# A change to a kernel

A Trainium2 kernel in raw Bass. Each change is traced through the code before it is run; then its result is given, and at the end why.

## The inputs

From the reference program:

~~~python
kernel_name = 'mk_xattn_ffn_d1_seqx_r8_9eff33'
~~~

The reference program's inputs, by name, type and shape:

~~~text
x: float32 [4, 256, 256]
ctx_512: float32 [4, 256, 64]
L0_xattn_W0: float32 [8, 64, 32]
L0_xattn_a_self0: float32 [8, 32]
L0_xattn_a_neigh0: float32 [8, 32]
L0_xattn_b0: float32 [8, 32]
L0_xattn_W1: float32 [8, 256, 32]
L0_xattn_a_self1: float32 [8, 32]
L0_xattn_a_neigh1: float32 [8, 32]
L0_xattn_b1: float32 [8, 32]
L0_ffn_attn_norm_w: float32 [256]
L0_ffn_q_w: float32 [2048, 256]
L0_ffn_k_w: float32 [512, 256]
L0_ffn_v_w: float32 [512, 256]
L0_ffn_o_w: float32 [256, 2048]
L0_ffn_q_norm_w: float32 [128]
L0_ffn_k_norm_w: float32 [128]
L0_ffn_ffn_norm_w: float32 [256]
L0_ffn_gate_w: float32 [8, 256]
L0_ffn_wg: float32 [8, 176, 256]
L0_ffn_wu: float32 [8, 176, 256]
L0_ffn_wd: float32 [8, 256, 176]
~~~

## The kernel

This version passes the check below. Parts that the changes do not touch are left out, as marked.

~~~python
import concourse.bass as bass
from concourse import mybir
from contextlib import ExitStack
import numpy as np
F32 = mybir.dt.float32
I32 = mybir.dt.int32
BF16 = mybir.dt.bfloat16
ALU = mybir.AluOpType
ACT = mybir.ActivationFunctionType
AX = mybir.AxisListType
P = 128
B, N, D = 4, 256, 256
T = N // P
KT = D // P
F_IN = 64
H, FO = 8, 32
FE = FO + 1
NP = 3
KZ = NP * 2 * H
HQ, HKV, HD = 16, 4, 128
G = HQ // HKV
E, I = 8, 176
EI = E * I
JT = EI // P
NU = 2 * T * 2
QU = (HQ + HKV) // G * T
LN_EPS, RMS_EPS = 1e-5, 1e-6
SCALE = float(HD) ** -0.5
MASKED = -1e30
MAGIC = 0x5F3759DF
C_ID = 0
C_CAUSAL = C_ID + P
C_COS = C_CAUSAL + P
C_SIN = C_COS + T * HD
C_PICK = C_SIN + T * HD
C_ONE = C_PICK + H
C_SELF = C_ONE + H
C_NEIGH = C_SELF + 1
C_TRI = C_NEIGH + 1
C_END = C_TRI + E * E
def constants():
    c = np.zeros((P, C_END), np.float32)
    c[:, C_ID:C_ID + P] = np.eye(P)
    c[:, C_CAUSAL:C_CAUSAL + P] = np.where(np.arange(P)[None, :] > np.arange(P)[:, None], MASKED, 0.0)
    freqs = (np.float32(1.0) / np.float32(1e6) ** (np.arange(0, HD, 2, dtype=np.float32) / np.float32(HD))).astype(np.float32)
    angle = np.outer(np.arange(N, dtype=np.float32), freqs).astype(np.float32)
    cos, sin = np.cos(angle), np.sin(angle)
    for t in range(T):
        rows = slice(t * P, (t + 1) * P)
        c[:, C_COS + t * HD:C_COS + (t + 1) * HD] = np.concatenate([cos[rows], cos[rows]], 1)
        c[:, C_SIN + t * HD:C_SIN + (t + 1) * HD] = np.concatenate([-sin[rows], sin[rows]], 1)
    for p in range(NP):
        for h in range(H):
            self_row, neigh_row = p * 2 * H + h, p * 2 * H + H + h
            c[neigh_row, C_PICK + h] = 1.0
            c[self_row, C_ONE + h] = 1.0
            c[self_row, C_SELF] = 1.0
            c[neigh_row, C_NEIGH] = 1.0
    for e in range(E):
        c[:, C_TRI + e * E:C_TRI + e * E + e] = 1.0
    spread = np.tile(np.repeat(np.eye(E, dtype=np.float32), I, axis=1), (NP, 1))
    return c, spread
N_A, N_B, N_P = 39, 64, 36
STEPS = 48
TERMS_AT = (1, 22)
PARTS_AT = (2, 24)
PAIRS_AT = (3, 26)
UNIT_AT = ((5, 6, 7, 8, 9, 10, 11, 12), (28, 29, 30, 31, 32, 33, 34, 35))
SCORE_LAG, TRANS_LAG, PV_LAG = 1, 4, 5
ELU_LAG = 1
MASK_AT = (2, 3, 4)
OUT_AT = 20
LN2_AT = (44, 44, 46)
HN_AT = 47
QKV_AT = (1, 2, 3, 4, 5, 6, 7, 8, 9, 10, 11, 11)
TURN_AT = (6, 7, 8, 9, 10, 11, 11, 12, 13, 14)
SCORE_AT = (10, 11, 12, 13, 14, 15, 16, 17, 18, 19, 20, 21)
SUM_AT = (12, 13, 14, 15, 15, 16, 17, 18, 19, 20, 21, 22)
PROBT_AT = (14, 15, 16, 17, 18, 19, 20, 21, 21, 22, 23, 24)
AV_AT = (15, 17, 18, 20, 21, 22, 23, 25)
OPROJ_AT = (24, 25, 26, 27, 28, 29, 30, 31)
NORM2_AT = ((27, 29), (31, 32))
H2T_AT = (31, 34)
GATE_AT = (35,)
HALF_AT = (32, 33, 34, 34)
UPDOWN_AT = (36, 37, 38, 38, 39, 40, 40, 41, 42, 43, 44)
MIXING = ((0, 0, 0), (0, 1, 3), (3, 4, 6), (6, 7, 9), (9, 10, 12), (12, 13, 15), (15, 16, 16)) + ((16, 16, 16),) * (JT - 7)
MIXT_AT = (41, 41)
MIX_AT = (42, 42, 43, 43, 44, 45)
DOWN_AT = (44, 45, 46, 47)
O_PARTS = len(OPROJ_AT) // T
KINDS = (("qkv", QKV_AT), ("turn", TURN_AT), ("score", SCORE_AT), ("probT", PROBT_AT), ("av", AV_AT),
# ... lines 93 to 98 left out
def work(s):
    return [(kind, n) for kind, steps in KINDS for n, at in enumerate(steps) if at == s]
def use(s):
    w = [x for x in work(s) if x[0] not in ("oproj", "down", "updown")]
    w += [("updown", n) for n, at in enumerate(UPDOWN_AT) if at == s]
    w += [("oproj", n) for n, at in enumerate(OPROJ_AT[O_PARTS - 1::O_PARTS]) if at == s]
    w += [("down", n) for n, at in enumerate(DOWN_AT[-T:]) if at == s]
    return w
def units(l, a):
    return [k for k, at in enumerate(UNIT_AT[l]) if at == a]
def done(l, t):
    return UNIT_AT[l][NU // T * (t + 1) - 1] + PV_LAG
def summed(s):
    return [n for n, at in enumerate(SUM_AT) if at == s]
SLOW = [("score", n) for n in range(3 * HKV)] + [("updown", n) for n in range(JT) if n not in (2, 3)] + [("qkv", n) for n in range(5)]
SLOW_BANKS, QUICK_BANKS = 2, 3
BANKS = SLOW_BANKS + QUICK_BANKS
ORDER = [w for s in range(STEPS) for w in work(s)]
PLACE, FILLS = {}, {}
# ... lines 118 to 124 left out
def block_program(nc, x, ctxT, w0, w1, gat_rows, norm_cols, qk_rows, wqkv, wo, wgate, wgu, wd, consts, spread, out):
    ctx = ExitStack()
    with ctx:
        def sb(name, shape, dt=F32):
            return ctx.enter_context(nc.sbuf_tensor(name, shape, dt))
        def pb(name, shape, dt=F32):
            return ctx.enter_context(nc.psum_tensor(name, shape, dt))
        def sem(name):
            return ctx.enter_context(nc.semaphore(name))
        cst = sb("cst", [P, C_END])
        ident = cst[:, C_ID:C_ID + P]
        identb = sb("identb", [P, P], BF16)
        causal = sb("causal", [P, P], BF16)
        expert_rows = sb("expert_rows", [NP * E, EI], BF16)
        rows = sb("rows", [P, 6 * D])
        w0x = sb("w0x", [F_IN, D + 2 * H])
        w1x = sb("w1x", [P, KT, D + 2 * H])
        cols = sb("cols", [P, 2 * KT])
        qkw = sb("qkw", [P, 2 * HD])
        rope_c = sb("rope_c", [P, 2, T, HD])
        rope_s = sb("rope_s", [P, 2, T, HD])
        wqkv_sb = sb("wqkv_sb", [P, KT, (HQ + 2 * HKV) * HD])
        wo_sb = sb("wo_sb", [P, HQ, D])
        wgate_sb = sb("wgate_sb", [P, KT, E])
        wgu_sb = sb("wgu_sb", [P, 2, KT, EI])
        wd_sb = sb("wd_sb", [P, JT, D])
        xin = sb("xin", [P, T, D])
        cin = sb("cin", [F_IN, N])
        stats = sb("stats", [P, T, 6])
        mv = sb("mv", [P, T, 2])
        rs_v = sb("rs_v", [P, 2 * T])
        rs_y = sb("rs_y", [P, 2 * T])
        rs_a = sb("rs_a", [P, 2 * T])
        maskv = sb("maskv", [P, T, N])
        feat = sb("feat", [P, T, H, FE])
        sn_res = sb("sn_res", [P, T, 2 * H])
        parts = sb("parts", [P, T, NP, 2 * H], BF16)
        partsT = sb("partsT", [KZ, N], BF16)
        pair_l = sb("pair_l", [KZ, N], BF16)
        pair_r = sb("pair_r", [KZ, H, N], BF16)
        zs = sb("zs", [P, 2, 2 * N])
        lr = sb("lr", [P, 2, 2 * N])
        tt = sb("tt", [P, 3, 2, N])
        gmn = sb("gmn", [P, 3, 2])
        gpT = sb("gpT", [P, 3, 2, T, P])
        gsum = sb("gsum", [P, H])
        go = rows[:, 2 * D:4 * D].rearrange("p (t d) -> p t d", t=T)
        gex = sb("gex", [P, T, D])
        wprod = gex[:, 0, :]
        x1 = sb("x1", [P, T, D])
        hid = sb("hid", [P, T, D])
        hn = gex
        hT = sb("hT", [P, KT, N])
        gT = hT
        early = sb("early", [P, 6, G * HD])[:, :, :]
        raw, sq = early[:, 0:3, :], early[:, 3:6, :]
        v_sb = sb("v_sb", [P, T, HKV * HD])
        m1 = sb("m1", [P, 4, G * HD])
        m2 = sb("m2", [P, 4, G * HD])
        ssq = sb("ssq", [P, QU * G])
        rms = sb("rms", [P, QU * G])
        rms_a = sb("rms_a", [P, QU * G])
        h2_v = sb("h2_v", [P, T])
        h2_m = sb("h2_m", [P, T])
        h2_y = sb("h2_y", [P, T])
        h2_a = sb("h2_a", [P, T])
        qT = sb("qT", [P, HQ, N])
        kT = sb("kT", [P, HKV, N])
        smx = sb("smx", [P, 3 * HKV, G])
        sneg = sb("sneg", [P, 3 * HKV, G])
        ssum = sb("ssum", [P, 3 * HKV, G])
        srcp = sb("srcp", [P, 3 * HKV, G])
        prob = sb("prob", [P, 5, 2 * N])
        pT0 = sb("pT0", [P, G, P])
        pT1 = sb("pT1", [P, T, G, P])
        oT = qT
        late = m1[:, :, :].rearrange("p a (t d) -> p a t d", t=T)
        hid2, osum, h2n = late[:, 0], late[:, 1], late[:, 2]
        ss2 = sb("ss2", [P, T])
        tokT = late[:, 3]
        lg = sb("lg", [P, T, E])
        lmx = sb("lmx", [P, T])
        lex = sb("lex", [P, T, E])
        spare = pT0[:, :, :].rearrange("p h q -> p (h q)")
        cmp1 = spare[:, N:N + T * E * E].rearrange("p (t e j) -> p t e j", t=T, e=E)
        cmp2 = spare[:, N + T * E * E:N + 2 * T * E * E].rearrange("p (t e j) -> p t e j", t=T, e=E)
# ... lines 211 to 214 left out
        ga = spare[:, 0:N]
        ah = early.rearrange("p a c -> p (a c)")[:, 0:JT * N].rearrange("p (j n) -> p j n", j=JT)
        yo = rows[:, 0:T * D].rearrange("p (t d) -> p t d", t=T)
        spread_in = ah[0:NP * E, :, :].rearrange("p j n -> p (j n)")[:, 0:EI]
        zb = pb("zb", [P, 512])
        tb = pb("tb", [P, 512])
        ob = pb("ob", [P, 512])
        bank = [pb(f"bank{k}", [P, 512]) for k in range(BANKS)]
        in_cst, in_w0, in_gat, in_x, in_c = sem("in_cst"), sem("in_w0"), sem("in_gat"), sem("in_x"), sem("in_c")
        in_qkv, in_o, in_gu, in_d = sem("in_qkv"), sem("in_o"), sem("in_gu"), sem("in_d")
        out_free = sem("out_free")
        x_used, c_used = sem("x_used"), sem("c_used")
        setup_v, setup_done = sem("setup_v"), sem("setup_done")
        dve_a = sem("dve_a")
        z_full, z_free = sem("z_full"), sem("z_free")
# ... lines 230 to 233 left out
        pv_done, o_free = sem("pv_done"), sem("o_free")
        gout_ready, gexp_ready, gres_ready, hn_ready = sem("gout_ready"), sem("gexp_ready"), sem("gres_ready"), sem("hn_ready")
        ln_seed, pool_a, ln_ready, hid_ready = sem("ln_seed"), sem("pool_a"), sem("ln_ready"), sem("hid_ready")
        dve_b = sem("dve_b")
        full = [sem(f"full{k}") for k in range(BANKS)]
        free = [sem(f"free{k}") for k in range(BANKS)]
        raw_ready, m1_ready, m2_ready = sem("raw_ready"), sem("m1_ready"), sem("m2_ready")
        k_ready, seed_ready, rms_ready, pool_b = sem("k_ready"), sem("seed_ready"), sem("rms_ready"), sem("pool_b")
# ... lines 242 to 245 left out
        def z_value(b, l, n):
            return b * 2 * (NU + 1) + l * (NU + 1) + n + 1
        def t_value(b, l, n):
            return b * 2 * (NU + 3) + l * (NU + 3) + n + 1
        def unit(b, l, k):
            return b * 2 * NU + l * NU + k
        def rq(g, t, h, n=1):
            at = (2 + 2 * g + t) * G + h
            return rms[:, at:at + n]
        def filled(eng, b, w):
            k, i = PLACE[w]
            eng.wait_ge(full[k], b * FILLS[k] + i + 1)
        def emptied(eng, b, w):
            k, i = PLACE[w]
            eng.wait_ge(free[k], b * FILLS[k] + i + 2)
        def emptied_all(eng, b, ws):
            last = {}
            for w in ws:
                last[PLACE[w][0]] = w
            for w in last.values():
                emptied(eng, b, w)
        def bank_of(w):
            return bank[PLACE[w][0]]
        def full_of(w):
            return full[PLACE[w][0]]
        def free_of(w):
            return free[PLACE[w][0]]
        @block.sync
        def _(sp):
            sp.dma_start(w0x[:, 0:D], w0).then_inc(in_w0, 16)
            sp.dma_start(rows[:, 0:2 * D], gat_rows[:, 0:2 * D]).then_inc(in_w0, 16)
            sp.dma_start(cst[:, :], consts).then_inc(in_cst, 16)
            sp.dma_start(cin[:, :], ctxT[0]).then_inc(in_c, 16)
            sp.dma_start(xin[:, :, :], x[0].rearrange("(t p) d -> p t d", p=P)).then_inc(in_x, 16)
            sp.dma_start(rows[:, 2 * D:6 * D], gat_rows[:, 2 * D:6 * D]).then_inc(in_gat, 16)
            sp.dma_start(w1x[:, :, 0:D], w1.rearrange("(k p) n -> p k n", p=P)).then_inc(in_gat, 16)
            sp.dma_start(spread_in, spread).then_inc(in_gat, 16)
            sp.dma_start(cols[:, :], norm_cols).then_inc(in_gat, 16)
            sp.dma_start(qkw[:, :], qk_rows).then_inc(in_gat, 16)
            sp.dma_start(wqkv_sb[:, :, :], wqkv.rearrange("(k p) n -> p k n", p=P)).then_inc(in_qkv, 16)
            sp.dma_start(wo_sb[:, :, :], wo.rearrange("(h p) n -> p h n", p=P)).then_inc(in_o, 16)
            sp.dma_start(wgate_sb[:, :, :], wgate.rearrange("(k p) n -> p k n", p=P)).then_inc(in_gu, 16)
            for m in range(2):
                sp.dma_start(wgu_sb[:, m, :, :], wgu[m].rearrange("(k p) n -> p k n", p=P)).then_inc(in_gu, 16)
            sp.dma_start(wd_sb[:, :, :], wd.rearrange("(j p) n -> p j n", p=P)).then_inc(in_d, 16)
            def load_inputs(b):
                sp.wait_ge(c_used, b)
                sp.dma_start(cin[:, :], ctxT[bass.ds(b, 1)].squeeze(0) if not isinstance(b, int) else ctxT[b]).then_inc(in_c, 16)
                sp.wait_ge(x_used, b)
                src = x[bass.ds(b, 1)].squeeze(0) if not isinstance(b, int) else x[b]
                sp.dma_start(xin[:, :, :], src.rearrange("(t p) d -> p t d", p=P)).then_inc(in_x, 16)
            def store(b):
                dst = out[bass.ds(b, 1)].squeeze(0) if not isinstance(b, int) else out[b]
                for t in range(T):
                    sp.wait_ge(y_ready, b * T + t + 1)
                    sp.dma_start(dst[t * P:(t + 1) * P, :], yo[:, t, :]).then_inc(out_free, 16)
            load_inputs(1)
            with sp.Fori(0, B - 2) as b:
                load_inputs(b + 2)
                store(b)
            store(B - 2)
            store(B - 1)
            sp.wait_ge(out_free, 16 * T * (B + 1))
        @block.tensor
        def _(pe):
            def gat(b, a):
                for l in range(2):
                    operands = [(cin, w0x)] if l == 0 else [(gT[:, k, :], w1x[:, k, :]) for k in range(KT)]
                    if a == TERMS_AT[l]:
                        if l == 0:
                            pe.wait_ge(in_c, (b + 1) * 16)
                        else:
                            pe.wait_ge(t_free, t_value(b, 0, NU + 2) + 1)
                            pe.nop(nofuse=True)
                        pe.wait_ge(t_free, t_value(b, l, 0))
                        for t in range(T):
# ... lines 322 to 324 left out
                        mm.then_inc(t_full, 1)
                    if a == PARTS_AT[l]:
                        pe.wait_ge(parts_ready, b * 2 + l + 1)
                        pe.wait_ge(t_free, t_value(b, l, 1))
                        pe.nop(nofuse=True)
                        for t in range(T):
                            mm = pe.transpose(tb[0:KZ, t * P // 2:(t + 1) * P // 2].bitcast(BF16),
                                              parts[:, t, :, :].rearrange("p a c -> p (a c)"), identb[:, :])
                        mm.then_inc(t_full, 1)
                        pe.wait_ge(z_free, z_value(b, l, 0))
# ... lines 335 to 339 left out
                    for k in units(l, a):
# ... lines 341 to 346 left out
                        pe.matmul(zb[:, :], pair_l[:, t * P:(t + 1) * P],
                                  pair_r[:, 2 * hp:2 * hp + 2, :].rearrange("k h m -> k (h m)"), start=True, stop=True)\
                          .then_inc(z_full, 1)
                    for k in units(l, a - TRANS_LAG):
# ... lines 351 to 368 left out
                if a in (OUT_AT, HN_AT):
# ... lines 370 to 374 left out
                    pe.wait_ge(t_free, t_value(b, l, NU + 2))
                    for k in range(KT):
                        for t in range(T):
                            mm = pe.transpose(tb[:, (k * T + t) * P:(k * T + t + 1) * P], gex[:, t, k * P:(k + 1) * P], ident)
                    mm.then_inc(t_full, 1)
            def experts_in(n, c0, c1):
                ps = bank_of(("updown", n))
                for m in range(2):
                    for k in range(KT):
                        mm = pe.matmul(ps[:, m * N + c0:m * N + c1], wgu_sb[:, m, k, n * P:(n + 1) * P], tokT[:, k, c0:c1],
                                       start=(k == 0), stop=(k == KT - 1))
                return mm
            def fill(b, w):
# ... lines 388 to 421 left out
                if kind in ("score", "av", "oproj", "gate", "updown", "mix", "down"):
                    pe.nop(nofuse=True)
                pe.wait_ge(free[bk], b * FILLS[bk] + turn + 1)
                if kind == "qkv":
                    c, t = (HKV, n) if n < 2 else (HKV + 1, n - 2) if n < 4 else divmod(n - 4, 2)
                    for k in range(KT):
                        mm = pe.matmul(ps[:, :], hT[:, k, t * P:(t + 1) * P], wqkv_sb[:, k, c * G * HD:(c + 1) * G * HD],
                                       start=(k == 0), stop=(k == KT - 1))
                elif kind == "turn":
                    for h in range(G):
                        src, dst = (slice(h * HD, (h + 1) * HD)), ps[:, h * P:(h + 1) * P]
                        if n < T:
                            mm = pe.transpose(dst, m1[:, n % 4, src], ident)
                        else:
                            pe.matmul(dst, m1[:, n % 4, src], ident, is_transpose=True, start=True, stop=False)
                            mm = pe.matmul(dst, m2[:, n % 4, src], ident, is_transpose=True, start=False, stop=True)
                elif kind == "score":
                    nk = P * (t + 1)
                    heads = range(G) if t == 0 else range(2 * (j - 1), 2 * (j - 1) + 2)
                    for i, h in enumerate(heads):
                        pe.matmul(ps[:, i * nk:(i + 1) * nk], qT[:, G * g + h, t * P:(t + 1) * P], kT[:, g, 0:nk],
                                  start=True, stop=False)
                        mm = pe.matmul(ps[:, (i + 1) * nk - P:(i + 1) * nk], identb[:, :], causal[:, :], start=False, stop=True)
                elif kind == "probT":
                    g, j = divmod(n, 3)
# ... lines 447 to 454 left out
                elif kind == "av":
                    if t == 0:
                        mm = pe.matmul(ps[:, :], v_sb[:, 0, g * HD:(g + 1) * HD], pT0[:, :, :].rearrange("p h q -> p (h q)"),
                                       start=True, stop=True)
                    else:
                        for m in range(T):
                            mm = pe.matmul(ps[:, :], v_sb[:, m, g * HD:(g + 1) * HD],
                                           pT1[:, m, :, :].rearrange("p h q -> p (h q)"), start=(m == 0), stop=(m == T - 1))
                elif kind == "h2T":
                    for k in range(KT):
                        mm = pe.transpose(ps[:, k * P:(k + 1) * P], h2n[:, n, k * P:(k + 1) * P], ident)
                elif kind == "gate":
                    for t in range(T):
                        for k in range(KT):
                            mm = pe.matmul(ps[:, t * E:(t + 1) * E], tokT[:, k, t * P:(t + 1) * P], wgate_sb[:, k, :],
                                           start=(k == 0), stop=(k == KT - 1))
                elif kind == "updown":
                    mm = experts_in(n, 0, P if n < len(HALF_AT) else N)
                elif kind == "mixT":
                    mm = pe.transpose(ps[0:NP * E, 0:P // 2].bitcast(BF16), mixp[:, n, :, :].rearrange("p a e -> p (a e)"), identb[:, :])
                elif kind == "mix":
                    for i, j in enumerate(range(2 * n, min(2 * n + 2, JT))):
                        mm = pe.matmul(ps[:, i * N:(i + 1) * N], expert_rows[:, j * P:(j + 1) * P], mixT[:, :], start=True, stop=True)
                if kind not in ("oproj", "down") and not (kind == "updown" and n < len(HALF_AT)):
                    mm.then_inc(full[bk], 1)
            def product(w, t, lhs, rhs, k0, k1, end):
                for k in range(k0, k1):
                    mm = pe.matmul(bank_of(w)[:, 0:D], lhs[:, k, t * P:(t + 1) * P], rhs[:, k, :], start=(k == 0), stop=(k == end - 1))
                if k1 == end:
                    mm.then_inc(full_of(w), 1)
            def long_products(b, s):
                for n in [n for n, at in enumerate(OPROJ_AT) if at == s]:
                    t, part = divmod(n, O_PARTS)
                    product(("oproj", t), t, oT, wo_sb, part * HQ // O_PARTS, (part + 1) * HQ // O_PARTS, HQ)
                for n in [n for n, at in enumerate(UPDOWN_AT[:len(HALF_AT)]) if at == s]:
                    emptied(pe, b, ("h2T", T - 1))
                    pe.nop(nofuse=True)
                    experts_in(n, P, N).then_inc(full_of(("updown", n)), 1)
                for n in [n for n, at in enumerate(DOWN_AT) if at == s]:
                    part, t = divmod(n, T)
                    if t == 0 and part == 1:
                        emptied_all(pe, b, [("mix", p) for p in range(3, (JT + 1) // 2)])
                    product(("down", t), t, ah, wd_sb, *((0, 6), (6, JT))[part], JT)
            pe.wait_ge(in_cst, 16)
            pe.wait_ge(setup_done, 1)
            for s in range(STEPS):
                if s == TERMS_AT[1]:
                    pe.wait_ge(setup_done, 2)
                gat(0, s)
            pe.wait_ge(setup_done, 3)
            pe.wait_ge(in_qkv, 16)
            pe.wait_ge(in_o, 16)
            pe.wait_ge(in_gu, 48)
            pe.wait_ge(in_d, 16)
            with pe.Fori(0, B - 1) as b:
                for s in range(STEPS):
                    gat(b + 1, s)
                    for w in work(s):
                        fill(b, w)
                    long_products(b, s)
            for s in range(STEPS):
                for w in work(s):
                    fill(B - 1, w)
                long_products(B - 1, s)
        @block.scalar
        def _(act):
            def gat(b, a):
                for l in range(2):
                    if a == PARTS_AT[l]:
                        act.wait_ge(z_full, z_value(b, l, 0))
                        act.activation(feat[:, :, :, 0:FO], zb[:, :].rearrange("p (t h o) -> p t h o", t=T, h=H), ACT.Copy)\
                           .then_inc(z_free, 1)
                    if a == PAIRS_AT[l]:
                        act.wait_ge(pair_l_ready, b * 2 + l + 1)
                        for h in range(H // 2):
                            ins = act.activation(pair_r[:, h, :], partsT[:, :], ACT.Identity, bias=cst[0:KZ, C_ONE + h:C_ONE + h + 1],
                                                 scale=cst[0:KZ, C_PICK + h:C_PICK + h + 1])
                            if h % 2:
                                ins.then_inc(pair_r0_ready, 1)
                    for k in units(l, a):
                        act.wait_ge(z_full, z_value(b, l, k + 1))
                        act.wait_ge(lrelu_done, unit(b, l, k) + 1)
                        act.activation(zs[:, k % 2, :], zb[:, :], ACT.Copy, scale=-1.0).then_inc(z_free, 1)
                    for k in units(l, a - TRANS_LAG):
                        act.wait_ge(t_full, t_value(b, l, k + 2))
                        if k >= 3:
                            act.wait_ge(pv_done, unit(b, l, k) - 2)
                        act.activation(gpT[:, k % 3, :, :, :].rearrange("p h m i -> p (h m i)"), tb[:, :], ACT.Exp).then_inc(t_free, 1)
                    for t in range(T):
                        if a == done(l, t) + ELU_LAG:
                            act.wait_ge(gout_ready, b * 2 * T + l * T + t + 1)
                            act.activation(gex[:, t, :], go[:, t, :], ACT.Exp).then_inc(gexp_ready, 1)
            def empty(b, w):
                kind, n = w
# ... lines 549 to 593 left out
            for s in range(STEPS):
                gat(0, s)
            act.wait_ge(setup_done, 3)
            with act.Fori(0, B - 1) as b:
                for s in range(STEPS):
# ... lines 599 to 605 left out
        def _(pool):
            links, links_a = [0], [0]
            def link(b, ins):
                links[0] += 1
                ins.then_inc(pool_b, 1)
                pool.wait_ge(pool_b, b * N_P + links[0])
            def link_a(b, ins):
                links_a[0] += 1
                ins.then_inc(pool_a, 1)
                pool.wait_ge(pool_a, b * 12 + links_a[0])
            def newton(link, b, y, a, v):
                link(b, pool.tensor_tensor(a, y, y, ALU.mult))
                link(b, pool.tensor_tensor(a, a, v, ALU.mult))
                pool.nop(nofuse=True)
                link(b, pool.tensor_scalar(a, a, -0.5, 1.5, ALU.mult, ALU.add))
                link(b, pool.tensor_tensor(y, y, a, ALU.mult))
            def gat(b, a):
                for l in range(2):
                    if a == PAIRS_AT[l]:
                        pool.wait_ge(pair_l_ready, b * 2 + l + 1)
                        pool.nop(nofuse=True)
                        for h in range(H // 2, H):
                            ins = pool.tensor_scalar(pair_r[:, h, :], partsT[:, :], cst[0:KZ, C_PICK + h:C_PICK + h + 1],
                                                     cst[0:KZ, C_ONE + h:C_ONE + h + 1], ALU.mult, ALU.add)
                            if h % 2:
                                ins.then_inc(pair_r1_ready, 1)
                    for k in units(l, a - SCORE_LAG):
                        pool.wait_ge(score_ready, unit(b, l, k) + 1)
                        pool.nop(nofuse=True)
                        for h in range(2):
                            ins = pool.tensor_scalar(tt[:, k % 3, h, :], tt[:, k % 3, h, :], -1.0, gmn[:, k % 3, h:h + 1],
                                                     ALU.mult, ALU.add)
                        ins.then_inc(shifted, 1)
                if a == LN2_AT[1]:
                    pool.wait_ge(ln_seed, b + 1)
                    pool.nop(nofuse=True)
                    links_a[0] = 0
                    for _ in range(3):
                        newton(link_a, b, rs_y[:, :], rs_a[:, :], rs_v[:, :])
                    pool.sem_inc(ln_ready, 1)
                    for t in range(T):
                        ins = pool.tensor_scalar(hid[:, t, :], x1[:, t, :], mv[:, t, 0:1], rs_y[:, t:t + 1], ALU.subtract, ALU.mult)
                    ins.then_inc(hid_ready, 1)
            def inverse_rms(b, c):
                lo, hi = ((0, 2 * G), (2 * G, 6 * G), (6 * G, 10 * G))[c]
                v, y, a = ssq[:, lo:hi], rms[:, lo:hi], rms_a[:, lo:hi]
                pool.wait_ge(seed_ready, b * 3 + c + 1)
                for _ in range(3):
                    newton(link, b, y, a, v)
                if c == 0:
                    pool.sem_inc(rms_ready, 1)
                else:
                    pool.nop(nofuse=True)
                    pool.tensor_scalar(y, y, SCALE, 1.0, ALU.mult, ALU.mult).then_inc(rms_ready, 1)
            def part(b, w):
# ... lines 661 to 675 left out
                elif kind == "oproj":
                    pool.wait_ge(hid2_ready, b * T + n + 1)
                    pool.tensor_tensor(osum[:, n, :], x1[:, n, :], hid2[:, n, :], ALU.add).then_inc(osum_ready, 1)
            def normalise(b, s):
                for n in summed(s):
                    nh, nk = (G, P) if n % 3 == 0 else (2, N)
                    pool.wait_ge(srcp_ready, b * 3 * HKV + n + 1)
                    pool.nop(nofuse=True)
                    for i in range(nh):
                        part_ = prob[:, n % 5, i * nk:(i + 1) * nk]
                        ins = pool.tensor_scalar(part_, part_, srcp[:, n, i:i + 1], 1.0, ALU.mult, ALU.mult)
                    ins.then_inc(prob_ready, 1)
            pool.wait_ge(setup_done, 1)
            for s in range(STEPS):
                gat(0, s)
            pool.wait_ge(setup_done, 3)
            with pool.Fori(0, B - 1) as b:
                links[0] = 0
# ... lines 694 to 704 left out
        A_LINKS, B_LINKS = [0], [0]
        @block.vector
        def _(dve):
            count = [0, 0]
            mixed = [0]
            def link_a(b, ins):
                count[0] += 1
                ins.then_inc(dve_a, 1)
                dve.wait_ge(dve_a, b * N_A + count[0])
            def link_b(b, ins):
                count[1] += 1
                ins.then_inc(dve_b, 1)
                dve.wait_ge(dve_b, b * N_B + count[1])
            def mark_b(ins):
                count[1] += 1
                ins.then_inc(dve_b, 1)
                return count[1]
            def first_guess(link, b, y, a, v):
                link(b, dve.tensor_scalar(a.bitcast(I32), v.bitcast(I32), 1, None, ALU.logical_shift_right))
                link(b, dve.tensor_scalar(y.bitcast(I32), a.bitcast(I32), -1, MAGIC, ALU.mult, ALU.add))
            def newton(link, b, y, a, v):
                link(b, dve.scalar_tensor_tensor(a, y, -0.5, y, ALU.mult, ALU.mult))
                link(b, dve.tensor_tensor(a, a, v, ALU.mult))
                link(b, dve.scalar_tensor_tensor(y, a, 1.5, y, ALU.add, ALU.mult))
            def moments(b):
                dve.nop(nofuse=True)
                for t in range(T):
                    ins = dve.bn_aggr(mv[:, t, :], stats[:, t, :])
                link_a(b, ins)
            def gat(b, a):
# ... lines 735 to 752 left out
                for l in range(2):
# ... lines 754 to 761 left out
                    if a == PARTS_AT[l]:
# ... lines 763 to 765 left out
                        dve.tensor_scalar(pair_l[:, :], partsT[:, :], cst[0:KZ, C_SELF:C_SELF + 1], cst[0:KZ, C_NEIGH:C_NEIGH + 1],
                                          ALU.mult, ALU.add).then_inc(pair_l_ready, 1)
                    if l == 0 and a == PAIRS_AT[0] + 1:
                        dve.wait_ge(z_full, z_value(b, 0, 0))
# ... lines 770 to 831 left out
            def part(b, w):
                kind, n = w
                ps = bank_of(w)
                if kind == "qkv" and n not in (2, 3):
# ... lines 836 to 846 left out
                    if u in (1, 5, 9):
# ... lines 848 to 851 left out
                        link_b(b, dve.tensor_scalar(a.bitcast(I32), v.bitcast(I32), 1, None, ALU.logical_shift_right))
                        dve.tensor_scalar(y.bitcast(I32), a.bitcast(I32), -1, MAGIC, ALU.mult, ALU.add).then_inc(seed_ready, 1)
                elif kind == "qkv" and n == 3:
                    dve.wait_ge(m2_ready, b * QU + 5)
# ... lines 856 to 887 left out
                elif kind == "oproj":
                    filled(dve, b, w)
                    if n == 0:
                        dve.wait_ge(hid_ready, b + 1)
                        dve.nop(nofuse=True)
                    dve.tensor_tensor(hid2[:, n, :], ps[:, 0:D], hid[:, n, :], ALU.add).then_inc(free_of(w), 1)
                    emptied(dve, b, w)
                    dve.tensor_tensor_reduce(h2n[:, n, :], hid2[:, n, :], hid2[:, n, :], 1.0, 0.0, ALU.mult, ALU.add, ss2[:, n:n + 1])\
                       .then_inc(hid2_ready, 1)
                    dve.wait_ge(hid2_ready, b * T + n + 1)
                    one = slice(n, n + 1)
                    dve.tensor_scalar(h2_m[:, one], ss2[:, one], -0.5 / D, -0.5 * RMS_EPS, ALU.mult, ALU.add)
                    link_b(b, dve.tensor_scalar(h2_v[:, one], ss2[:, one], 1.0 / D, RMS_EPS, ALU.mult, ALU.add))
                elif kind == "h2T":
                    filled(dve, b, w)
                    for k in range(KT):
                        ins = dve.tensor_scalar(tokT[:, k, n * P:(n + 1) * P], ps[:, k * P:(k + 1) * P], cols[:, KT + k:KT + k + 1], None,
                                                ALU.mult)
                    ins.then_inc(free_of(w), 1)
                elif kind == "gate":
                    filled(dve, b, w)
                    link_b(b, dve.tensor_copy(lg[:, :, :].rearrange("p t e -> p (t e)"), ps[:, 0:T * E]))
                    ins = dve.tensor_reduce(lmx[:, :], lg[:, :, :], AX.X, ALU.max)
                    ins.then_inc(free_of(w), 1)
                    emptied(dve, b, w)
                    for t in range(T):
                        dve.tensor_scalar(lmx[:, t:t + 1], lmx[:, t:t + 1], -1.0, None, ALU.mult).then_inc(lneg_ready, 1)
                elif kind == "updown":
                    dve.wait_ge(tanh_ready, b * JT + n + 1)
                    at = mark_b(dve.scalar_tensor_tensor(ga[:, :], th[:, n % 3, :], 1.0, ps[:, 0:N], ALU.add, ALU.mult))
                    for i in range(*MIXING[n][0:2]):
                        mixing(b, i)
# ... lines 920 to 932 left out
                elif kind == "down":
                    filled(dve, b, w)
                    dve.wait_ge(osum_ready, b * T + n + 1)
                    dve.wait_ge(out_free, (b + 1) * 16 * T)
                    dve.tensor_tensor(yo[:, n, :], osum[:, n, :], ps[:, 0:D], ALU.add).then_inc(free_of(w), 1)
                    emptied(dve, b, w)
                    dve.sem_inc(y_ready, 1)
            def reciprocals(b, s):
                for n in summed(s):
                    nh = G if n % 3 == 0 else 2
                    emptied(dve, b, ("score", n))
                    dve.reciprocal(srcp[:, n, 0:nh], ssum[:, n, 0:nh]).then_inc(srcp_ready, 1)
            def second_norm(b, s):
                for t in range(T):
                    one = slice(t, t + 1)
                    y, a, m = h2_y[:, one], h2_a[:, one], h2_m[:, one]
                    if s == NORM2_AT[t][0]:
                        first_guess(link_b, b, y, a, h2_v[:, one])
                    if s in NORM2_AT[t]:
                        for _ in range(1 if s == NORM2_AT[t][0] else 2):
                            link_b(b, dve.scalar_tensor_tensor(a, y, m, y, ALU.mult, ALU.mult))
                            link_b(b, dve.scalar_tensor_tensor(y, a, 1.5, y, ALU.add, ALU.mult))
                    if s == NORM2_AT[t][1]:
                        dve.tensor_scalar(h2n[:, t, :], hid2[:, t, :], h2_y[:, one], None, ALU.mult).then_inc(h2n_ready, 1)
            def mixing(b, i):
                wide = [P, T, E, E]
                mine, other = lex[:, :, :].unsqueeze(3).broadcast_to(wide), lex[:, :, :].unsqueeze(2).broadcast_to(wide)
                tri = cst[:, C_TRI:C_TRI + E * E].rearrange("p (e j) -> p e j", e=E).unsqueeze(1).broadcast_to(wide)
                sums = lmx[:, :].unsqueeze(2).broadcast_to([P, T, E])
                if i == 0:
                    dve.wait_ge(lexp_ready, (b + 1) * T)
                else:
                    dve.wait_ge(dve_b, b * N_B + mixed[0])
                dve.nop(nofuse=True)
                if i in (0, 8):
                    ins = dve.tensor_reduce(lmx[:, :], lex[:, :, :], AX.X, ALU.add)
                elif i in (1, 10):
                    ins = dve.reciprocal(lmx[:, :], lmx[:, :])
                elif i in (2, 11):
                    ins = dve.tensor_tensor(lex[:, :, :], lex[:, :, :], sums, ALU.mult)
                elif i == 3:
                    dve.tensor_tensor(cmp1, other, mine, ALU.is_gt)
                    ins = dve.tensor_tensor(cmp2, other, mine, ALU.is_ge)
                elif i == 4:
                    ins = dve.tensor_tensor(cmp2, cmp2, tri, ALU.mult)
                elif i == 5:
                    ins = dve.tensor_tensor(cmp1, cmp1, cmp2, ALU.max)
                elif i == 6:
                    ins = dve.tensor_reduce(rank[:, :, :], cmp1, AX.X, ALU.add)
                elif i == 7:
                    ins = dve.scalar_tensor_tensor(lex[:, :, :], rank[:, :, :], 2.0, lex[:, :, :], ALU.is_lt, ALU.mult)
                elif i == 9:
                    ins = dve.tensor_scalar(lmx[:, :], lmx[:, :], 1e-9, None, ALU.add)
                elif i == 12:
                    ins = dve.tensor_copy(mixp[:, :, 0, :], lex[:, :, :])
                elif i == 13:
                    ins = dve.tensor_tensor(rank[:, :, :], lex[:, :, :], mixp[:, :, 0, :], ALU.subtract)
                elif i == 14:
                    ins = dve.tensor_copy(mixp[:, :, 1, :], rank[:, :, :])
                elif i == 15:
                    dve.tensor_tensor(mixp[:, :, 2, :], rank[:, :, :], mixp[:, :, 1, :], ALU.subtract).then_inc(mix_ready, 1)
                    return
                mixed[0] = mark_b(ins)
            n_setup = [0]
            def link(ins):
                n_setup[0] += 1
                ins.then_inc(setup_v, 1)
                dve.wait_ge(setup_v, n_setup[0])
            def apply_terms(l):
                for k in range(1 if l == 0 else KT):
                    wx = w0x[:, :] if l == 0 else w1x[:, k, :]
                    np_ = F_IN if l == 0 else P
                    for v in range(2):
                        link(dve.tensor_tensor(wprod[0:np_, :], wx[:, 0:D], rows[0:np_, (2 * l + v) * D:(2 * l + v + 1) * D], ALU.mult))
                        link(dve.tensor_reduce(wx[:, D + v * H:D + (v + 1) * H], wprod[0:np_, :].rearrange("p (h o) -> p h o", h=H),
                                               AX.X, ALU.add))
            def rope_tables():
                for m in range(2):
                    for t in range(T):
                        w_ = qkw[:, m * HD:(m + 1) * HD]
                        link(dve.tensor_tensor(rope_c[:, m, t, :], cst[:, C_COS + t * HD:C_COS + (t + 1) * HD], w_, ALU.mult))
                        for c in range(2):
                            half = slice(c * HD // 2, (c + 1) * HD // 2)
                            sines = cst[:, C_SIN + t * HD + c * HD // 2:C_SIN + t * HD + (c + 1) * HD // 2]
                            other = qkw[:, m * HD + (1 - c) * HD // 2:m * HD + (2 - c) * HD // 2]
                            link(dve.tensor_tensor(rope_s[:, m, t, half], sines, other, ALU.mult))
            dve.wait_ge(in_w0, 32)
            apply_terms(0)
            dve.wait_ge(in_cst, 16)
            link(dve.tensor_copy(identb[:, :], ident))
            for t in range(T):
                link(dve.memset(feat[:, t, :, FO:FE], 1.0))
            dve.sem_inc(z_free, 1)
            dve.sem_inc(t_free, 1)
            dve.sem_inc(o_free, 1)
            dve.sem_inc(lrelu_done, 2)
            dve.sem_inc(m1_ready, 3)
            dve.sem_inc(m2_ready, 3)
            dve.sem_inc(out_free, 16 * T)
            for k in range(BANKS):
                dve.sem_inc(free[k], 1)
            dve.sem_inc(setup_done, 1)
            for s in range(STEPS):
                gat(0, s)
                if s == PARTS_AT[0]:
                    dve.wait_ge(in_gat, 80)
                    apply_terms(1)
                    dve.sem_inc(setup_done, 1)
                if s == PARTS_AT[1]:
                    rope_tables()
                    link(dve.tensor_copy(causal[:, :], cst[:, C_CAUSAL:C_CAUSAL + P]))
                    link(dve.tensor_copy(expert_rows[:, :], spread_in))
                    dve.sem_inc(setup_done, 1)
            assert count[0] == N_A, count
            with dve.Fori(0, B - 1) as b:
                count[:] = [0, 0]
                for s in range(STEPS):
                    gat(b + 1, s)
                    for w in use(s):
                        part(b, w)
                    second_norm(b, s)
                    reciprocals(b, s)
            assert count[1] == N_B, count
            count[:] = [0, 0]
            for s in range(STEPS):
                for w in use(s):
                    part(B - 1, w)
                second_norm(B - 1, s)
                reciprocals(B - 1, s)
def kernel(**inputs):
    import numpy as _np
    import concourse.bacc as _bacc
    from concourse import mybir as _mybir
    from concourse.bass_utils import run_bass_kernel_spmd as _run
    i = {k: _np.asarray(v) for k, v in inputs.items()}
    g = {k[len("L0_xattn_"):]: v for k, v in i.items() if k.startswith("L0_xattn_")}
    f = {k[len("L0_ffn_"):]: v for k, v in i.items() if k.startswith("L0_ffn_")}
    def on_rows(*vectors):
        return _np.concatenate([_np.broadcast_to(v.reshape(1, -1), (P, v.size)) for v in vectors], 1)
    arrays = {
        "x": i["x"],
        "ctxT": i["ctx_512"].transpose(0, 2, 1),
        "w0": g["W0"].transpose(1, 0, 2).reshape(F_IN, D),
        "w1": g["W1"].transpose(1, 0, 2).reshape(D, D),
        "gat_rows": on_rows(g["a_self0"], g["a_neigh0"], g["a_self1"], g["a_neigh1"], g["b0"], g["b1"]),
        "norm_cols": _np.concatenate([f["attn_norm_w"].reshape(KT, P).T, f["ffn_norm_w"].reshape(KT, P).T], 1),
        "qk_rows": on_rows(f["q_norm_w"], f["k_norm_w"]),
        "wqkv": _np.concatenate([f["q_w"], f["k_w"], f["v_w"]], 0).T,
# ... lines 1081 to 1089 left out
    args = [nc.dram_tensor(k, v.shape, _mybir.dt.from_np(v.dtype), kind="ExternalInput").ap() for k, v in arrays.items()]
    args.append(nc.dram_tensor("out_dram", (B, N, D), _mybir.dt.float32, kind="ExternalOutput").ap())
# ... lines 1092 to 1095 left out
~~~

## The check

Each version is built for the chip and then run in the instruction-level simulator with its race detector on. The run must end, and the outputs must be finite and agree with the reference within bounds. A version can fail by a data race, a semaphore race, a deadlock, NaN or inf, wrong values, a read of memory that it has not written, or a refusal by the build. The simulator fills memory that was never written with NaN and refuses most reads of bytes that still belong to an earlier tile.

## Change 1, to the kernel above

~~~diff
--- before.py
+++ after.py
@@ -61,6 +61,9 @@
     spread = np.tile(np.repeat(np.eye(E, dtype=np.float32), I, axis=1), (NP, 1))
     return c, spread
 N_A, N_B, N_P = 39, 64, 36
+TERMS1_AT, ROPE_AT = (14, 15), (37, 38, 39)
+WAKE = {1: 2, 2: 4, 5: 2, 6: 2, 7: 2, 8: 14, 18: 5, 20: 3, 22: 3, 24: 6, 28: 3, 29: 3, 30: 3, 31: 14, 41: 20}
+WAKE.update({s: 2 for s in tuple(range(9, 18)) + tuple(range(32, 41))})
 STEPS = 48
 TERMS_AT = (1, 22)
 PARTS_AT = (2, 24)
@@ -170,7 +173,6 @@
         gsum = sb("gsum", [P, H])
         go = rows[:, 2 * D:4 * D].rearrange("p (t d) -> p t d", t=T)
         gex = sb("gex", [P, T, D])
-        wprod = gex[:, 0, :]
         x1 = sb("x1", [P, T, D])
         hid = sb("hid", [P, T, D])
         hn = gex
@@ -180,6 +182,7 @@
         raw, sq = early[:, 0:3, :], early[:, 3:6, :]
         v_sb = sb("v_sb", [P, T, HKV * HD])
         m1 = sb("m1", [P, 4, G * HD])
+        wprod, rows1 = m1[:, 0, 0:D], early[:, 4, :]
         m2 = sb("m2", [P, 4, G * HD])
         ssq = sb("ssq", [P, QU * G])
         rms = sb("rms", [P, QU * G])
@@ -277,7 +280,8 @@
             sp.dma_start(cst[:, :], consts).then_inc(in_cst, 16)
             sp.dma_start(cin[:, :], ctxT[0]).then_inc(in_c, 16)
             sp.dma_start(xin[:, :, :], x[0].rearrange("(t p) d -> p t d", p=P)).then_inc(in_x, 16)
-            sp.dma_start(rows[:, 2 * D:6 * D], gat_rows[:, 2 * D:6 * D]).then_inc(in_gat, 16)
+            sp.dma_start(rows1, gat_rows[:, 2 * D:4 * D]).then_inc(in_gat, 16)
+            sp.dma_start(rows[:, 4 * D:6 * D], gat_rows[:, 4 * D:6 * D]).then_inc(in_gat, 16)
             sp.dma_start(w1x[:, :, 0:D], w1.rearrange("(k p) n -> p k n", p=P)).then_inc(in_gat, 16)
             sp.dma_start(spread_in, spread).then_inc(in_gat, 16)
             sp.dma_start(cols[:, :], norm_cols).then_inc(in_gat, 16)
@@ -495,12 +499,16 @@
                     if t == 0 and part == 1:
                         emptied_all(pe, b, [("mix", p) for p in range(3, (JT + 1) // 2)])
                     product(("down", t), t, ah, wd_sb, *((0, 6), (6, JT))[part], JT)
+            def keep_clock(n):
+                for _ in range(n):
+                    pe.matmul(bank[BANKS - 1][:, :], identb[:, :], identb[:, :].unsqueeze(1).broadcast_to([P, 4, P]), start=True, stop=True)
             pe.wait_ge(in_cst, 16)
             pe.wait_ge(setup_done, 1)
             for s in range(STEPS):
                 if s == TERMS_AT[1]:
                     pe.wait_ge(setup_done, 2)
                 gat(0, s)
+                keep_clock(WAKE.get(s, 0))
             pe.wait_ge(setup_done, 3)
             pe.wait_ge(in_qkv, 16)
             pe.wait_ge(in_o, 16)
@@ -998,26 +1006,38 @@
                 n_setup[0] += 1
                 ins.then_inc(setup_v, 1)
                 dve.wait_ge(setup_v, n_setup[0])
-            def apply_terms(l):
-                for k in range(1 if l == 0 else KT):
-                    wx = w0x[:, :] if l == 0 else w1x[:, k, :]
-                    np_ = F_IN if l == 0 else P
-                    for v in range(2):
-                        link(dve.tensor_tensor(wprod[0:np_, :], wx[:, 0:D], rows[0:np_, (2 * l + v) * D:(2 * l + v + 1) * D], ALU.mult))
-                        link(dve.tensor_reduce(wx[:, D + v * H:D + (v + 1) * H], wprod[0:np_, :].rearrange("p (h o) -> p h o", h=H),
-                                               AX.X, ALU.add))
-            def rope_tables():
-                for m in range(2):
-                    for t in range(T):
-                        w_ = qkw[:, m * HD:(m + 1) * HD]
-                        link(dve.tensor_tensor(rope_c[:, m, t, :], cst[:, C_COS + t * HD:C_COS + (t + 1) * HD], w_, ALU.mult))
-                        for c in range(2):
-                            half = slice(c * HD // 2, (c + 1) * HD // 2)
-                            sines = cst[:, C_SIN + t * HD + c * HD // 2:C_SIN + t * HD + (c + 1) * HD // 2]
-                            other = qkw[:, m * HD + (1 - c) * HD // 2:m * HD + (2 - c) * HD // 2]
-                            link(dve.tensor_tensor(rope_s[:, m, t, half], sines, other, ALU.mult))
+            def apply_terms(l, k):
+                wx = w0x[:, :] if l == 0 else w1x[:, k, :]
+                np_ = F_IN if l == 0 else P
+                for v in range(2):
+                    row = rows[0:np_, v * D:(v + 1) * D] if l == 0 else rows1[:, v * D:(v + 1) * D]
+                    link(dve.tensor_tensor(wprod[0:np_, :], wx[:, 0:D], row, ALU.mult))
+                    link(dve.tensor_reduce(wx[:, D + v * H:D + (v + 1) * H], wprod[0:np_, :].rearrange("p (h o) -> p h o", h=H),
+                                           AX.X, ALU.add))
+            def rope_tables(m):
+                for t in range(T):
+                    w_ = qkw[:, m * HD:(m + 1) * HD]
+                    link(dve.tensor_tensor(rope_c[:, m, t, :], cst[:, C_COS + t * HD:C_COS + (t + 1) * HD], w_, ALU.mult))
+                    for c in range(2):
+                        half = slice(c * HD // 2, (c + 1) * HD // 2)
+                        sines = cst[:, C_SIN + t * HD + c * HD // 2:C_SIN + t * HD + (c + 1) * HD // 2]
+                        other = qkw[:, m * HD + (1 - c) * HD // 2:m * HD + (2 - c) * HD // 2]
+                        link(dve.tensor_tensor(rope_s[:, m, t, half], sines, other, ALU.mult))
+            def setup(s):
+                if s == TERMS1_AT[0]:
+                    dve.wait_ge(in_gat, 96)
+                if s in TERMS1_AT:
+                    apply_terms(1, TERMS1_AT.index(s))
+                if s == TERMS1_AT[1]:
+                    dve.sem_inc(setup_done, 1)
+                if s in ROPE_AT[:2]:
+                    rope_tables(ROPE_AT.index(s))
+                if s == ROPE_AT[2]:
+                    link(dve.tensor_copy(causal[:, :], cst[:, C_CAUSAL:C_CAUSAL + P]))
+                    link(dve.tensor_copy(expert_rows[:, :], spread_in))
+                    dve.sem_inc(setup_done, 1)
             dve.wait_ge(in_w0, 32)
-            apply_terms(0)
+            apply_terms(0, 0)
             dve.wait_ge(in_cst, 16)
             link(dve.tensor_copy(identb[:, :], ident))
             for t in range(T):
@@ -1034,15 +1054,7 @@
             dve.sem_inc(setup_done, 1)
             for s in range(STEPS):
                 gat(0, s)
-                if s == PARTS_AT[0]:
-                    dve.wait_ge(in_gat, 80)
-                    apply_terms(1)
-                    dve.sem_inc(setup_done, 1)
-                if s == PARTS_AT[1]:
-                    rope_tables()
-                    link(dve.tensor_copy(causal[:, :], cst[:, C_CAUSAL:C_CAUSAL + P]))
-                    link(dve.tensor_copy(expert_rows[:, :], spread_in))
-                    dve.sem_inc(setup_done, 1)
+                setup(s)
             assert count[0] == N_A, count
             with dve.Fori(0, B - 1) as b:
                 count[:] = [0, 0]
~~~

### Trace

1. The diff in order.
 - Hunk 1 adds `TERMS1_AT = (14, 15)`, `ROPE_AT = (37, 38, 39)` and the table `WAKE`.
 - Hunks 2 and 3 move `wprod` from `gex[:, 0, :]` to `m1[:, 0, 0:D]` and name `rows1 = early[:, 4, :]`.
 - Hunk 4 splits one DMA: columns 2D:4D of `gat_rows` go to `rows1`, columns 4D:6D to `rows[:, 4 * D:6 * D]`. There are now six increments of `in_gat`.
 - Hunk 5 adds `keep_clock`: PE matmuls into `bank[4]` in the prologue, with no semaphore.
 - Hunk 6 cuts `apply_terms` and `rope_tables` into per-step pieces called by `setup(s)`, which waits `in_gat` for 96.
 - Hunk 7 removes the block after `gat(0, s)` at steps 2 and 24, with its `in_gat` wait for 80, and calls `setup(s)`.

2. Does the new count agree? The DMAs that raise `in_gat` are `rows1`, `rows[4D:6D]`, `w1x`, `spread_in`, `cols` and `qkw`: six times 16 is 96. `dve.wait_ge(in_gat, 96)` asks for the full total, so after it all six have landed.

3. Do `rows1` and `spread_in` overlap? `early` has 6 blocks of 512 elements. `rows1` is block 4, elements 2048 to 2559, and 512 equals 2D, so the shape fits. `spread_in` is 24 partitions of elements 0 to 1407. They are disjoint. The other users of `early` (`raw`, `sq`, `ah`) belong to the block part; Scalar and Pool reach it only after `setup_done` 3, which Vector raises at step 39 after its last read of `rows1` at step 15. PE does not write SBUF. No conflict in the printed lines.

4. Is `wprod` in `m1` safe? Vector writes and reads it before the loop and at steps 14 and 15, each operation followed by a wait through `link`. The printed prologue of Scalar and Pool does not touch `m1`, and both wait for `setup_done` 3 before the loop. `np_` is 64 for layer 0, starting at partition 0, as are the other operands. Closed by `act.wait_ge(setup_done, 3)` and the same line on Pool.

5. Semaphore `setup_done`: 1 before the steps, 2 at step 15, 3 at step 39. PE waits for 2 at its step 22, where it needs the extra columns of `w1x`. Vector at steps up to 15 needs only layer 0 work, issued by PE by about step 17, so PE is not blocked by its step 22 wait. Vector's steps 16 to 39 need PE beyond 22, and PE goes on once 2 is present. The wait for 3 comes after all 48 steps. No cycle.

6. `keep_clock`: the first call is at step 1, `WAKE[1] = 2`, after PE has waited for `setup_done` 1, which follows the link on the copy into `identb`. The output is 512 fp32 columns, exactly one bank, and the moving operand has 4 by 128 = 512 columns with a zero step, bf16 on both sides. Step 41 issues 20. Does anything else touch `bank[4]` then? The printed `gat` code uses `zb`, `tb` and `ob`; the banks are read only by block parts, which wait on `full` semaphores, and `keep_clock` raises none of these. The first `fill` into bank 4 comes later in PE order, and the Trainium skill's page on TensorE says matmuls start and complete in program order. Whether the builder accepts a three-dimensional moving operand against a two-dimensional output is not printed; the element counts agree.

7. Now the removed wait. Before, `dve.wait_ge(in_gat, 80)` stood after `gat(0, 2)`, so every Vector instruction from step 3 on was ordered after all `in_gat` DMAs. Now the first such wait is in `setup(14)`, which runs after `gat(0, 14)`. Which data of these DMAs is read between? `cols` and `qkw` serve the block and rope pieces, and `w1x` and `rows1` serve `apply_terms(1, k)`; those come after step 14. There remains `rows[:, 4D:6D]`, which holds `b0` and `b1` according to `on_rows(... g["b0"], g["b1"])`.

8. When is `b0` needed? NU = 2·2·2 = 8, so `done(0, 0)` is `UNIT_AT[0][3] + PV_LAG` = 8 + 5 = 13, and `done(0, 1)` is 12 + 5 = 17. Scalar at step 14 waits `gout_ready` and computes `act.activation(gex[:, t, :], go[:, t, :], ACT.Exp)`, with no bias tensor. So `b0` has to be in `go[:, 0, :]` before `gout_ready` rises for t = 0. Pool's `gat` is wholly printed and adds no bias; Scalar's neither. The addition therefore falls to Vector, in the left-out lines 770 to 831, naturally at `a == done(l, t)`, step 13.

9. Could that addition sit later than the wait? The diff itself argues against it. `go` is `rows[:, 2 * D:4 * D]`, the old home of the layer 1 rows, and `gex` the old home of `wprod`. Moving both away is necessary only if `go` and `gex` are already being written by steps 13 and 14, before `apply_terms(1, ...)`. Even if Vector made `go` at step 14, `gat(0, s)` stands before `setup(s)`. At t = 1, step 17, the read is after the wait and is ordered.

10. Does some other wait order the bias DMA before Vector at step 13? Vector has waited `in_w0` 32 and `in_cst` 16, and through `gat` presumably `in_x`; all are earlier transfers. The Trainium skill's DMA page says completion is not FIFO per issuing engine and that the ordering available is the completion semaphore. PE has waited `in_cst` and `in_c`, and waits `in_qkv` only after the prologue. No printed wait on any engine for `in_gat` precedes step 14. Left-out lines of `gat` might hold one, but the earlier version needed none there, and the diff adds none.

11. What would it look like? The read of `rows[:, 4D:5D]` by Vector and the DMA's write of it have nothing between them. In time the transfer probably lands long before step 13, so values would likely be right, but the race detector judges order, not luck. If it had not landed, the read would be of memory that was never written, which the simulator fills with NaN.

12. Weighing. Buffers, counts, bank 4 and `setup_done` close. The one fault found is the bias row, read at step 13 before the first `in_gat` wait at step 14; it rests on the position of an addition in left-out lines, strongly implied by `gout_ready` and the Exp on `go`. The forecast is a data race between the DMA into `rows[:, 4 * D:6 * D]` and Vector's bias addition in the prologue; the smaller risks are the operand shape in `keep_clock` and NaN.

Verdict before the run: it fails with a data race (chance of passing: 21 in 100).

### Result

The version failed with a data race.

~~~text
RaceCondition: Single-core race (core 0)
READ(rows) without proper synchronization with prior op WRITE(rows) that updates in_gat to 32, but this READ only waited on in_gat >= 0. The prior op is SDMA packets on HWDGE queue of SP (qSPDynamicHW) engines 0,1,2,3,4,5,6,7,8,9,10,11,12,13,14,15 (#6 on engine 0).
Prior Instruction I-58 :  SP DMACopy out=[dt.float32@rows_set+1024:[[1536, 128], [1, 512]]] in=[dt.float32@gat_rows_dram_set+1024:[[1536, 128], [1, 512]]] queue=qSPDynamicHW mode=Copy oob_is_err=True cce_op=AluOpType.bypass single_packet=False ant_dge_precooked=True  update:S[in_gat]+=16
Current Instruction I-4021 : DVE TensorTensor wait:S[o_free]>=2 out=[dt.float32@rows_set+512:[[1536, 128], [1, 256]]] in=[dt.float32@rows_set+512:[[1536, 128], [1, 256]], dt.float32@rows_set+1024:[[1536, 128], [1, 256]]] op=AluOpType.add  update:S[gout_ready]++1
~~~

## Trying a fix

Step 8 found it: I-4021 adds `rows` at +1024, the start of 4D:5D and so `b0`, into `go[:, 0, :]`, while I-58, which takes `in_gat` to 32, is unawaited. The full wait for 96 must precede step 13, likely the addition's place.

~~~diff
--- before.py
+++ after.py
@@ -1025,5 +1025,5 @@
                         link(dve.tensor_tensor(rope_s[:, m, t, half], sines, other, ALU.mult))
             def setup(s):
-                if s == TERMS1_AT[0]:
+                if s == done(0, 0) - 1:
                     dve.wait_ge(in_gat, 96)
                 if s in TERMS1_AT:
~~~

`done(0, 0) - 1` is 12, so `setup(12)` waits for all 96 before `gat(0, 13)`, and both `b0` additions and the later readers of the six transfers follow it. The count does not change and the DMAs wait on nothing that Vector does later, so no cycle arises. What remains is a bias read before step 13 in left-out lines, or a fault in `keep_clock` that the race hid. Chance of passing: 87 in 100.

The patched version passed the check.

The run confirms, in the simulator and not on a chip, that a wait for 96 in `setup(12)` removes the race. The patch cures the fault. It gives up the overlap of the six transfers with Vector's steps 13 and 14, and asks for more than the bias DMA; a semaphore of that DMA's own would order less. Naming step 13 and two additions of `b0` guesses at left-out lines. No hunk was tested alone.

## Why change 1 failed

The rule comes from the Trainium skill's page on DMA: only the full count of the completion semaphore shows that data has landed. One semaphore serves six DMAs here, so a smaller count than 96 would not show that the bias rows are in place. Before the change, `dve.wait_ge(in_gat, 80)` at `PARTS_AT[0]` = 2 was the full count of five DMAs, and the add was protected only by standing after it in Vector's program.

On a chip nothing in the failing program holds the add back, so a late transfer would give a wrong bias. An early one would hide the fault (not run).

The trace in hindsight. The forecast was right. Steps 7 and 8 decided it and hold. Recounted: 6 · 16 = 96, NU = 8, 8 + 5 = 13, 12 + 5 = 17, `rows1` at 2048 to 2559, `spread_in` at 0 to 1407. One detail of step 6 is false: no printed `gat` line uses `ob`, which is printed only where it is allocated; the conclusion about `bank[4]` does not depend on it. Step 7 also leaves `spread_in` out of its list of the transfers; its printed first read is at step 39, after the wait, so the conclusion stands.

Steps 8 to 10 rested on left-out lines of Vector's `gat`. The message confirms the add, its operand at 4D and the missing wait, but not its step number; with the pass of the patched version it is fixed only between `setup(12)` and `setup(14)`. That pass also shows that the build accepts the operand shape of `keep_clock`, and that the check finds no fault in the use of `bank[4]`, the `setup_done` order and the new homes of `wprod` and `rows1`, all taken together. NaN, raised in step 11, was not reported.

To carry over. When a semaphore wait is moved later in an engine's program, list every buffer filled by the DMAs it covered and find the first read or write of each, including those that relied on the wait only by standing after it.
